# A change to a kernel

A Trainium2 kernel in raw Bass. Each change is traced through the code before it is run; then its result is given, and at the end why.

## The inputs

The reference program's inputs, by name, type and shape:

~~~text
x: float32 [32, 128, 256]
ctx_1024: float32 [32, 128, 256]
mask_BxS2_bf1: bool [32, 128]
L0_attn_w_ln1: float32 [256]
L0_attn_w_ln2: float32 [256]
L0_attn_W_qkvz: float32 [256, 3072]
L0_attn_W_ba: float32 [256, 16]
L0_attn_conv_w: float32 [2048, 4]
L0_attn_dt_bias: float32 [8]
L0_attn_A_log: float32 [8]
L0_attn_gate_norm_w: float32 [128]
L0_attn_W_out: float32 [1024, 256]
L0_attn_W_router: float32 [256, 8]
L0_attn_W_gate_e: float32 [8, 256, 128]
L0_attn_W_up_e: float32 [8, 256, 128]
L0_attn_W_down_e: float32 [8, 128, 256]
L0_xattn_Wq: float32 [256, 256]
L0_xattn_bq: float32 [256]
L0_xattn_Wk: float32 [256, 256]
L0_xattn_bk: float32 [256]
L0_xattn_Wv: float32 [256, 256]
L0_xattn_bv: float32 [256]
L0_xattn_Wo: float32 [256, 256]
L0_xattn_bo: float32 [256]
L0_ffn_col_emb: float32 [16, 256]
L0_ffn_gate_w1: float32 [256, 128]
L0_ffn_gate_b1: float32 [128]
L0_ffn_gate_w2: float32 [128, 16]
L0_ffn_gate_b2: float32 [16]
L0_ffn_W_cols: float32 [16, 256, 64]
L0_ffn_b_cols: float32 [16, 64]
L0_ffn_proj_w: float32 [1024, 256]
L0_ffn_proj_b: float32 [256]
L0_ffn_ln_g: float32 [256]
L0_ffn_ln_b: float32 [256]
~~~

## The kernel

This version passes the check below. Parts that the changes do not touch are left out, as marked.

~~~python
from contextlib import ExitStack
import numpy as np
import concourse.bass as bass
import concourse.mybir as mybir
F32 = mybir.dt.float32
BF16 = mybir.dt.bfloat16
U8 = mybir.dt.uint8
U32 = mybir.dt.uint32
ALU = mybir.AluOpType
ACT = mybir.ActivationFunctionType
AX_X = mybir.AxisListType.X
P = 128
D = 256
KC = D // P
# ... lines 15 to 20 left out
NEXP = 8
# ... lines 22 to 28 left out
FILL = 1e8 * HD ** 0.5
CONST = {}
_at = 0
for _name, _width in (("ident", P), ("upto", P), ("later", P), ("below", P),
# ... lines 33 to 37 left out
def constants():
# ... lines 39 to 43 left out
    put("ident", (p == f) * 1.0)
# ... lines 45 to 60 left out
        self.sem = ctx.enter_context(nc.semaphore(name))
# ... lines 62 to 64 left out
        return (self.sem, n * self.per if c == self.per else n * self.per - (self.per - c))
def first(n):
    return isinstance(n, int) and n == 1
ORDER = dict(
# ... lines 69 to 85 stand in the diff
def build(nc, x_d, ctx_d, mask_d, const_d, spread_d, wqkvz_d, wba_d, convw_d, ln12_d, dt_d, alog_d, gnw_d, wout_d,
          wr_d, wg_d, wu_d, wd_d, wq_d, wk_d, wv_d, wo_d, bq_d, bk_d, bv_d, bo_d, ce_d, w1_d, b1_d, w2_d, b2_d,
          wc_d, bc_d, wp_d, bp_d, lng_d, lnb_d, out_d):
    B = x_d.shape[0]
    with ExitStack() as ctx:
        def sb(name, shape, dt=F32):
            return ctx.enter_context(nc.sbuf_tensor(name, shape, dt))
        def sig(name, per=1):
            return Signal(ctx, nc, name, per)
# ... lines 95 to 103 left out
        wr = sb("wr", [P, KC, NEXP])
        wg = sb("wg", [P, KC, NEXP * P])
        wu = sb("wu", [P, KC, NEXP * P])
        wd = sb("wd", [P, NEXP, D])
        wq = sb("wq", [P, KC, 4 * P])
        wk = sb("wk", [P, KC, 4 * P])
        wv = sb("wv", [P, KC, D])
        wo = sb("wo", [P, 2, D])
        bq = sb("bq", [P, 4])
        bk = sb("bk", [P, 4])
        rows = sb("rows", [P, 5, D])
        BV, BO, BP, LG, LB = range(5)
# ... lines 116 to 132 left out
        ident = con("ident")
# ... lines 134 to 171 left out
        core = u
        hmid = sb("hmid", [P, D])
        xh = sb("xh", [P, D])
        cin = sb("cin", [P, D])
        m_u8 = sb("m_u8", [P, P], U8)
        madj = sb("madj", [P, P])
        cT = sb("cT", [P, KC, P])
# ... lines 179 to 182 left out
        x2T = sb("x2T", [P, KC, P])
        rl = sb("rl", [P, NEXP])
# ... lines 185 to 188 left out
        r12 = sb("r12", [P, 2, NEXP])
        route = sb("route", [P, NEXP])
        y1p = sb("y1p", [P, D])
# ... lines 192 to 196 left out
        y1T = sb("y1T", [P, KC, P])
        qT = sb("qT", [P, 4, P])
        kT = sb("kT", [P, 4, P])
        smax = sb("smax", [P, NH])
        nmax = sb("nmax", [P, NH])
        esum = sb("esum", [P, NH])
        rinv = sb("rinv", [P, NH])
        prob = sb("prob", [P, 4, 4, P])
# ... lines 205 to 211 stand in the diff
        y2 = sb("y2", [P, D])
        y2pb = sb("y2pb", [P, D])
        y2lb = sb("y2lb", [P, D])
# ... lines 215 to 217 left out
        gc, gcw, coreT = sg, act_, sg
# ... lines 219 to 228 left out
        y3g = x2
        y4 = sb("y4", [P, D])
        yout = sb("yout", [P, D])
# ... lines 232 to 237 stand in the diff
        PAIRS = ((slice(0, BLK), slice(BLK, 2 * BLK)), (slice(2 * BLK, 3 * BLK), slice(3 * BLK, P)))
        def quad(bank):
            return bank[:, :].rearrange("p (a b) -> p a b", b=P)
# ... lines 241 to 269 left out
        coreT_ps, coreT_ok, out_ps, h_ok, xh_ok = sig("coreT_ps", 2), sig("coreT_ok", 2), sig("out_ps"), sig("h_ok"), sig("xh_ok")
        cT_ps, cT_ok, madj_ok, k_ps, v_ps, k_ok, v_ok = (sig("cT_ps"), sig("cT_ok"), sig("madj_ok"), sig("k_ps"),
                                                         sig("v_ps"), sig("k_ok"), sig("v_ok"))
# ... lines 273 to 280 stand in the diff
        probT_ps, pTa_ok, pTv_ok = sig("probT_ps", 4), sig("probT_act", 2), sig("probT_dve", 2)
        sum_ps, pv_ps, rsum_ok, ao_ok, xo_ps = sig("sum_ps"), sig("pv_ps"), sig("rsum_ok"), sig("ao_ok"), sig("xo_ps")
        y2b_ok, rx_ok, y2T_ps, y2T_ok = sig("y2b_ok", 2), sig("rx_ok", 3), sig("y2T_ps"), sig("y2T_ok")
# ... lines 284 to 288 left out
        loads_b = [(wout, wout_d), (gnw, gnw_d), (wr, wr_d), (wg, wg_d), (wu, wu_d), (wd, wd_d), (wq, wq_d), (wk, wk_d), (wv, wv_d),
                   (bq, bq_d), (bk, bk_d), (w1, w1_d), (w2, w2_d), (wc, wc_d), (bc, bc_d), (wp, wp_d), (b1, b1_d)]
# ... lines 291 to 301 left out
        def heads(t, half):
            return t[:, 4 * half:4 * half + 4, :]
# ... lines 304 to 356 left out
        def _(pe):
            mm, tr = nc.tensor.matmul, nc.tensor.transpose
# ... lines 359 to 363 left out
            def qkv(n, g):
                bank, block = GROUPS[g]
# ... lines 366 to 400 left out
            def values(n, half):
# ... lines 402 to 406 left out
            def exponents(n, half):
# ... lines 408 to 411 left out
                bank = (0, 3)[half]
                pe.wait_ge(*(gseg_ok, gsegb_ok)[half](n))
                mm(A[bank][:, :], ident_bf[:, :], below_bf[:, :], start=True, stop=False)
                mm(A[bank][:, :], con("later"), heads(gseg, half), start=False, stop=True).then_inc(decay_ps.sem, 1)
# ... lines 416 to 447 left out
            def a_pa(n):
# ... lines 449 to 460 left out
            def a_mt(n):
                pe.wait_ge(*zfull_ok(n)).then_inc(pe_passed.sem, 1)
                for h in range(HV):
                    last = mm(A[0][TOP, 64 * h:64 * h + 64], zfull[TOP, h, TOP], kkT[TOP, h, BOT], start=True, stop=True)
                last.then_inc(carry_ps.sem, 1)
            def solve_w(n, half):
                pe.wait_ge(*carry_ok(n))
                pe.wait_ge(*u_ok(n, 1 + half)).then_inc(pe_passed.sem, 1)
                for b in range(4):
                    h = 4 * half + b
                    last = mm(A[(0, 3)[half]][BOT, b * P:(b + 1) * P], carryT[:, h, :], u[TOP, h, :], start=True, stop=True)
                last.then_inc(w_ps.sem, 1)
            def score_z(n, half):
# ... lines 474 to 476 left out
                for b in range(4):
                    h = 4 * half + b
                    last = mm(A[1 + half][:, b * P:(b + 1) * P], zfull[:, h, :], scoreT[:, h, :], start=True, stop=True)
                last.then_inc(sz_ps.sem, 1)
            def read(n, half):
                pe.wait_ge(*sz_ok(n, 1 + half))
                pe.wait_ge(*w_ok(n, 1 + half))
                for b in range(4):
                    h = 4 * half + b
                    last = mm(A[1 + half][:, b * P:(b + 1) * P], szT[:, h, :], u[:, h, :], start=True, stop=True)
                last.then_inc(o_ps.sem, 1)
            def core_T(n, half):
# ... lines 489 to 491 left out
                for b in range(4):
                    last = tr(Bk[half][:, b * P:(b + 1) * P], core[:, 4 * half + b, :], ident)
                last.then_inc(coreT_ps.sem, 1)
            def project(n, half):
# ... lines 496 to 498 left out
                for h in range(4 * half, 4 * half + 4):
                    last = mm(Bk[3][:, 0:D], coreT[:, h, :], wout[:, h, :], start=(h == 0), stop=(h == HV - 1))
                if half == 1:
                    last.then_inc(out_ps.sem, 1)
            def b_cT(n):
                pe.wait_ge(*c_loaded(n))
                for c in range(KC):
                    last = tr(Bk[0][:, c * P:(c + 1) * P], cin[:, c * P:(c + 1) * P], ident)
                last.then_inc(cT_ps.sem, 1)
            def b_v(n):
# ... lines 509 to 511 left out
                for c in range(KC):
                    last = mm(Bk[2][:, 0:D], cT[:, c, :], wv[:, c, :], start=(c == 0), stop=(c == KC - 1))
                last.then_inc(v_ps.sem, 1)
            def b_x2T(n):
                pe.wait_ge(*x2_ok(n))
                for c in range(KC):
                    last = tr(Bk[3][:, c * P:(c + 1) * P], x2[:, c * P:(c + 1) * P], ident)
                last.then_inc(x2T_ps.sem, 1)
            def b_router(n):
                pe.wait_ge(*x2T_ok(n))
                for c in range(KC):
                    last = mm(Bk[0][:, 0:NEXP], x2T[:, c, :], wr[:, c, :], start=(c == 0), stop=(c == KC - 1))
                last.then_inc(rl_ps.sem, 1)
            def gate_up(n, i):
                w, half, bank = ((wg, 0, 1), (wu, 0, 2), (wg, 1, 3), (wu, 1, 0))[i]
                if i == 1:
# ... lines 528 to 553 stand in the diff
                pe.wait_ge(*yn(n))
                for c in range(KC):
                    last = tr(Bk[0][:, c * P:(c + 1) * P], y1[:, c * P:(c + 1) * P], ident)
                last.then_inc(y1T_ps.sem, 1)
            def b_q(n):
# ... lines 559 to 565 stand in the diff
                pe.wait_ge(*q_ok(n))
                pe.wait_ge(*k_ok(n))
                for b in range(4):
                    for j in range(4):
                        r = slice(32 * j, 32 * j + 32)
                        last = mm(Bk[j][:, b * P:(b + 1) * P], qT[r, b, :], kT[r, b, :], start=True, stop=True)
                        if b == 3:
                            last.then_inc(s_ps.sem, 1)
            def prob_T(n, b):
                pe.wait_ge(*prob_ok(n, b + 1))
                for j in range(4):
                    last = tr(Bk[b][:, j * P:(j + 1) * P], prob[:, b, j, :], ident)
                last.then_inc(probT_ps.sem, 1)
            def c_R(n):
                pe.wait_ge(*pTv_ok(n, 1))
                pe.wait_ge(*rexp_ok(n))
                for b in range(2):
                    last = tr(Bk[1][:, b * P:(b + 1) * P], rexp[:, b, :], ident)
                last.then_inc(sum_ps.sem, 1)
            def c_pv(n):
                pe.wait_ge(*pTa_ok(n, 2))
                pe.wait_ge(*pTv_ok(n, 2)).then_inc(pe_passed.sem, 1)
                for b in range(4):
                    for j in range(4):
                        o, c = b // 2, b % 2
                        last = mm(Bk[0][32 * j:32 * j + 32, o * P:(o + 1) * P], vpad[:, 4 * o + j, HD * c:HD * c + 32],
                                  probT[:, j, b, :], start=(c == 0), stop=(c == 1))
                last.then_inc(pv_ps.sem, 1)
            def c_xo(n):
                pe.wait_ge(*ao_ok(n))
                for b in range(2):
                    last = mm(Bk[2][:, 0:D], aoT[:, b, :], wo[:, b, :], start=(b == 0), stop=(b == 1))
                last.then_inc(xo_ps.sem, 1)
            def c_y2T(n):
                pe.wait_ge(*c_yn(n, 1))
                for c in range(KC):
                    last = tr(Bk[3][:, c * P:(c + 1) * P], y2[:, c * P:(c + 1) * P], ident)
                last.then_inc(y2T_ps.sem, 1)
            def c_h(n):
                pe.wait_ge(*y2T_ok(n))
                for c in range(KC):
                    last = mm(Bk[0][:, 0:P], w1[:, c, :], y2T[:, c, :], start=(c == 0), stop=(c == KC - 1))
                last.then_inc(hg_ps.sem, 1)
                for c in range(KC):
                    mm(Bk[1][:, 0:NCOL], y2T[:, c, :], cenT[:, c, :], start=(c == 0), stop=(c == KC - 1))
            def columns(n, half):
                for b in range(4):
                    o = (4 * half + b) * P
                    for c in range(KC):
                        last = mm(Bk[2 + half][:, b * P:(b + 1) * P], wc[:, c, o:o + P], y2T[:, c, :],
                                  start=(c == 0), stop=(c == KC - 1))
                last.then_inc(c_ps.sem, 1)
            def c_lg(n):
                pe.wait_ge(*hT_ok(n))
                mm(Bk[1][:, 32:32 + NCOL], hT[:, :], w2[:, :], start=True, stop=True).then_inc(lg_ps.sem, 1)
            def c_wT(n):
                pe.wait_ge(*lchain(n, 5))
                tr(Bk[0][0:NCOL, 0:P], onehot[:, :], ident).then_inc(wT_ps.sem, 1)
            def c_spread(n):
                pe.wait_ge(*wT_ok(n))
                for half in range(2):
                    for b in range(4):
                        o = (4 * half + b) * P
                        last = mm(Bk[half][:, b * P:(b + 1) * P], spread_bf[:, o:o + P], wT[:, :], start=True, stop=True)
                    last.then_inc(wb_ps.sem, 1)
            def mix(n, half):
                pe.wait_ge(*gcw_ok(n, 1 + half))
                for b in range(4 * half, 4 * half + 4):
                    last = mm(Bk[2][:, 0:D], gcw[:, b, :], wp[:, b, :], start=(b == 0), stop=(b == 7))
# ... lines 635 to 639 left out
            for c in range(KC):
                last = tr(Bk[1][:, c * P:c * P + NCOL], cen[:, c * P:(c + 1) * P], const[0:NCOL, 0:NCOL])
            last.then_inc(ce_ps.sem, 1)
            pe.wait_ge(prep.sem, PREP)
            def before_b():
                pe.wait_ge(w_b.sem, W_B)
            steps = dict(a_xT=a_xT, a_ba=a_ba, a_ss=a_ss, a_st=a_st, a_kk=a_kk, a_qk=a_qk, a_pa=a_pa, a_pb=a_pb, a_mt=a_mt, b_cT=b_cT, b_v=b_v, b_x2T=b_x2T,
                         b_router=b_router, b_k=b_k, b_y1T=b_y1T, b_q=b_q, c_s=c_s, c_R=c_R, c_pv=c_pv, c_xo=c_xo, c_y2T=c_y2T, c_h=c_h,
# ... lines 648 to 654 stand in the diff
                for i in range(4):
                    steps[f"{name}{i}"] = lambda n, f=f, i=i: f(n, i)
            for name, count, f in (("a_la", 4, level_a), ("a_lb", 4, level_b)):
                for k in range(count):
# ... lines 659 to 662 left out
        def _(act):
# ... lines 664 to 667 left out
            def a_xT(n):
                act.wait_ge(*xnT_ps(n))
                fn(xnT[:, :, :], A[0][:, 0:D], ACT.Copy).then_inc(xnT_ok.sem, 1)
            def qkv(n, g):
                bank, block = GROUPS[g]
                act.wait_ge(*qkv_ps(n, g + 1))
                fn(ypad[:, block:block + 4, TAPS - 1:], quad(A[bank]), ACT.Copy).then_inc(y_ok.sem, 1)
                for b in range(4):
                    c = block + b
                    fn(acc[:, c, :], A[bank][:, b * P:(b + 1) * P], ACT.Copy, scale=convw[:, c, TAPS - 1:TAPS])\
                        .then_inc(tap_last.sem, 1)
            def zgate(n, half):
                act.wait_ge(*z_ps(n, 1 + half))
                fn(heads(zs, half), quad(A[1 + half]), ACT.Silu).then_inc(zs_ok.sem, 1)
            def a_ba(n):
                act.wait_ge(*ba_ps(n))
                fn(ba[:, :], A[0][:, D:D + 2 * HV], ACT.Copy).then_inc(ba_ok.sem, 1)
# ... lines 685 to 693 left out
            def a_st(n):
                act.wait_ge(*ss_ps(n))
                fn(ssT, A[3][:, 0:2 * P].rearrange("p (e t) -> p e t", t=P), ACT.Copy).then_inc(ssT_ok.sem, 1)
            def a_ln(n):
# ... lines 698 to 700 left out
                fn(gate[:, LNP, :], gate[:, EABS, :], ACT.Ln, bias=ones[:, 0:1]).then_inc(eln.sem, 1)
            def exponents(n, half):
                act.wait_ge(*decay_ps(n, 1 + half))
                fn(heads(decay, half), quad(A[(0, 3)[half]]), ACT.Exp).then_inc(decay_ok.sem, 1)
            def a_zf(n):
                act.wait_ge(*z_ok(n))
                for b in range(NBLK):
                    r = slice(BLK * b, BLK * (b + 1))
                    fn(zfull[r, :, r], zblk[r, :, :], ACT.Copy)
            def a_zo(n):
                act.wait_ge(*join_ps(n))
                for up, low in PAIRS:
                    last = fn(zfull[low, :, up], A[3][low, 0:HV * BLK].rearrange("p (h c) -> p h c", c=BLK), ACT.Copy,
                              scale=-1.0)
                last.then_inc(zfull_ok.sem, 1)
            def a_mt(n):
                act.wait_ge(*carry_ps(n))
                fn(carryT, A[0][TOP, :].rearrange("p (h c) -> p h c", c=64), ACT.Copy).then_inc(carry_ok.sem, 1)
            def score_z(n, half):
                act.wait_ge(*sz_ps(n, 1 + half))
                fn(heads(szT, half), quad(A[1 + half]), ACT.Copy).then_inc(sz_ok.sem, 1)
# ... lines 722 to 727 left out
            def core_T(n, half):
                act.wait_ge(*coreT_ps(n, 1 + half))
                fn(heads(coreT, half), quad(Bk[half]), ACT.Copy).then_inc(coreT_ok.sem, 1)
            def b_cT(n):
                act.wait_ge(*cT_ps(n))
                fn(cT[:, :, :], Bk[0][:, 0:D], ACT.Copy).then_inc(cT_ok.sem, 1)
            def b_sum(n):
                act.wait_ge(*h_ok(n))
                fn(junk_b[:, :], hmid[:, :], ACT.Square, accum_out=st_b[:, 0:1]).then_inc(h_sumsq.sem, 1)
            def b_x2T(n):
                act.wait_ge(*x2T_ps(n))
                fn(x2T[:, :, :], Bk[3][:, 0:D], ACT.Copy).then_inc(x2T_ok.sem, 1)
            def b_rl(n):
                act.wait_ge(*rl_ps(n))
                fn(rl[:, :], Bk[0][:, 0:NEXP], ACT.Copy).then_inc(rl_ok.sem, 1)
            def expert_silu(n, half):
                act.wait_ge(*gu_ps(n, 1 + 2 * half))
                fn(heads(sg, half), quad(Bk[(1, 3)[half]]), ACT.Silu).then_inc(sg_ok.sem, 1)
# ... lines 746 to 761 stand in the diff
                for b in range(4):
                    s = 8 * (b // 2) + 2 * j + b % 2
                    last = fn(prob[:, j, b, :], Bk[j][:, b * P:(b + 1) * P], ACT.Exp, scale=HD ** -0.5,
                              bias=nmax[:, 4 * j + b:4 * j + b + 1], accum_out=esum[:, s:s + 1])
                last.then_inc(prob_ok.sem, 1)
            def prob_T(n, i):
                act.wait_ge(*probT_ps(n, 2 * i + 1))
                fn(probT[:, 2 * i, :, :], quad(Bk[2 * i]), ACT.Copy).then_inc(pTa_ok.sem, 1)
            def c_R(n):
                act.wait_ge(*sum_ps(n))
                fn(rsum, Bk[1][:, 0:D].rearrange("p (a b) -> p a b", b=P), ACT.Copy).then_inc(rsum_ok.sem, 1)
            def a_seg(n):
                act.wait_ge(*gates(n, 7))
                for h in range(4, HV):
                    last = fn(gseg[:, h, :], con("upto"), ACT.Copy, scale=gate[:, G, h:h + 1])
                last.then_inc(gsegb_ok.sem, 1)
            def c_y2T(n):
                act.wait_ge(*y2T_ps(n))
                fn(y2T[:, :, :], Bk[3][:, 0:D], ACT.Copy).then_inc(y2T_ok.sem, 1)
            def c_h(n):
                act.wait_ge(*hg_ps(n))
                fn(hT[:, :], Bk[0][:, 0:P], ACT.Gelu, bias=b1[:, 0:1]).then_inc(hT_ok.sem, 1)
            def columns(n, half):
                act.wait_ge(*c_ps(n, 1 + half))
                for b in range(4):
                    last = fn(gc[:, 4 * half + b, :], Bk[2 + half][:, b * P:(b + 1) * P], ACT.Gelu,
                              bias=bc[:, 4 * half + b:4 * half + b + 1])
# ... lines 789 to 792 left out
            def c_te(n):
                act.wait_ge(*lchain(n, 6))
                fn(lg[:, LTE, :], lg[:, LOGIT, :], ACT.Tanh, scale=0.5, bias=lsm[:, 1:2]).then_inc(ltanh.sem, 1)
            def c_wT(n):
                act.wait_ge(*wT_ps(n))
                fn(wT[:, :], Bk[0][0:NCOL, 0:P], ACT.Copy).then_inc(wT_ok.sem, 1)
# ... lines 799 to 803 left out
            act.wait_ge(filled.sem, FILLS)
            act.wait_ge(prep.sem, PREP)
            steps = dict(a_sum=a_sum, a_xT=a_xT, a_ba=a_ba, a_sq=a_sq, a_st=a_st, a_ln=a_ln, a_zf=a_zf, a_zo=a_zo, a_mt=a_mt, a_seg=a_seg, c_R=c_R, b_cT=b_cT,
# ... lines 807 to 813 stand in the diff
            for name, f in (("a_qkv", qkv), ("a_mix", silu), ("c_exp", exps)):
                for i in range(4):
                    steps[f"{name}{i}"] = lambda n, f=f, i=i: f(n, i)
            run(steps, ORDER["act"], act, before_b)
        @block.vector
        def _(dve):
            tt, ts, stt = nc.vector.tensor_tensor, nc.vector.tensor_scalar, nc.vector.scalar_tensor_tensor
            def a_xn(n):
                dve.wait_ge(*x_rstd(n))
                dve.wait_ge(*x_loaded(n))
                stt(xn[:, :], xin[:, :], st_a[:, 2:3], ln12[:, 0, :], ALU.mult, ALU.mult).then_inc(x_norm.sem, 1)
            def taps(n, g, k):
                if k == 0:
                    dve.wait_ge(*y_ok(n, g + 1))
                for b in range(4):
# ... lines 829 to 833 left out
                    stt(acc[:, c, :], ypad[:, c, k:k + P], convw[:, c, k:k + 1], acc[:, c, :],
                        ALU.mult, ALU.add).then_inc(conv.sem, 1)
            def a_ss(n):
                dve.wait_ge(*st_ps(n))
                ts(sse[:, :].rearrange("p (q e) -> p q e", e=2),
                   A[3][:, 2 * P:4 * P].rearrange("p (e q r) -> p q e r", q=4, r=32)[:, :, :, 0], EPS_RMS, None, ALU.add).then_inc(sse_ok.sem, 1)
            def values(n, half):
# ... lines 841 to 844 left out
                tt(heads(u, half), quad(A[1 + half]), cols(irk[:, 4 * half:4 * half + 4], P), ALU.mult)\
                    .then_inc(u_ok.sem, 1)
            def times_decay(out, bank):
                return tt(out[:, :, :].rearrange("p (a b) f -> p a b f", b=2),
                          quad(bank).unsqueeze(2).to_broadcast([P, 4, 2, P]),
# ... lines 850 to 857 left out
            def a_init(n):
                dve.wait_ge(*kkT_ok(n))
                dve.wait_ge(*kscale(n))
                for b in range(NBLK):
                    r = slice(BLK * b, BLK * (b + 1))
                    last = tt(diag[r, :, :], kkT[r, :, r], cols(ckk[r, :], BLK), ALU.mult)
# ... lines 864 to 867 left out
                tt(zinit[:, :, :], diagT[:, :, :], pairc[:, :, :], ALU.mult).then_inc(init_ok.sem, 1)
                dve.wait_ge(*init_ok(n, 3))
                for half in range(2):
                    tt(heads(zblk, half), heads(zinit, half), heads(eyec, half), ALU.add).then_inc(z_ok.sem, 1)
                for half in range(2):
                    dve.wait_ge(*z_ok(n, 1 + half))
                    nc.vector.transpose(heads(xblk, half), heads(zblk, half)).then_inc(x_ok.sem, 1)
            def product(half):
                return A_LEVEL[half][:, 4 * half * BLK:4 * (half + 1) * BLK].rearrange("p (h c) -> p h c", c=BLK)
            def level_a(n, k, half):
                o = CONST["levels"][0] + BLK * k
                dve.wait_ge(*la_ps(n, 2 * k + 1 + half))
                tt(heads(ablk, half), product(half), const[:, o:o + BLK].unsqueeze(1).to_broadcast([P, 4, BLK]),
                   ALU.mult).then_inc(a_ok.sem, 1)
            def level_b(n, k, half):
                dve.wait_ge(*lb_ps(n, 2 * k + 1 + half))
                tt(heads(zblk, half), heads(zblk, half), product(half), ALU.subtract).then_inc(z_ok.sem, 1)
                dve.wait_ge(*z_ok(n, 2 * k + 3 + half))
                nc.vector.transpose(heads(xblk, half), heads(zblk, half)).then_inc(x_ok.sem, 1)
            def a_pa(n):
# ... lines 888 to 890 left out
            def solve_w(n, half):
                dve.wait_ge(*w_ps(n, 1 + half))
                tt(u[BOT, 4 * half:4 * half + 4, :], u[BOT, 4 * half:4 * half + 4, :], quad(A[(0, 3)[half]])[BOT, :, :],
                   ALU.subtract).then_inc(w_ok.sem, 1)
            def core_(n, half):
                dve.wait_ge(*o_scale(n, 6 + 4 * half))
                for h in range(4 * half, 4 * half + 4):
                    last = stt(core[:, h, :], A[1 + half][:, (h % 4) * P:(h % 4 + 1) * P], ostat[:, OSC, h:h + 1],
                               zs[:, h, :], ALU.mult, ALU.mult)
                last.then_inc(core_ok.sem, 1)
            def b_hid(n):
                dve.wait_ge(*out_ps(n))
                dve.wait_ge(*x_res(n))
                tt(hmid[:, :], xres[:, :], Bk[3][:, 0:D], ALU.add).then_inc(h_ok.sem, 1)
            def stats(n, k, y):
                done, base = (c_bn, 2 * k - 2) if k else (ln_bn, 0)
                nc.vector.bn_stats(bn[:, k, :], y[:, :]).then_inc(done.sem, 1)
                dve.wait_ge(*done(n, base + 1)).then_inc(dve_passed.sem, 1)
                nc.vector.bn_aggr(mv[:, k, :], bn[:, k, :]).then_inc(done.sem, 1)
            def normalize(n, k, out, y):
                dve.wait_ge(*(c_rstd(n, 2 * k) if k else ln_rstd(n)))
                return ts(out[:, :], y[:, :], mv[:, k, 0:1], lnv[:, k, 1:2], ALU.subtract, ALU.mult)
            def b_v(n):
                dve.wait_ge(*v_ps(n))
                v, bias = (t.rearrange("p (o c j d) -> p o c j d", o=2, c=2, j=4) for t in (Bk[2][:, 0:D], rows[:, BV, :]))
                for c in range(2):
                    last = tt(vpad[:, :, 2 * HD * c:2 * HD * c + HD].rearrange("p (o j) d -> p o j d", o=2), v[:, :, c, :, :],
                              bias[:, :, c, :, :], ALU.add)
                last.then_inc(v_ok.sem, 1)
            def b_x2(n):
                dve.wait_ge(*h_rstd(n))
                stt(x2[:, :], hmid[:, :], st_b[:, 2:3], ln12[:, 1, :], ALU.mult, ALU.mult).then_inc(x2_ok.sem, 1)
            def b_top(n):
                dve.wait_ge(*rl_ok(n)).then_inc(dve_passed.sem, 1)
                nc.vector.max(top8[:, :], rl[:, :]).then_inc(top_ok.sem, 1)
                dve.wait_ge(*top_ok(n, 1)).then_inc(dve_passed.sem, 1)
                nc.vector.max_index(idx8[:, :], top8[:, :], rl[:, :]).then_inc(top_ok.sem, 1)
# ... lines 928 to 952 stand in the diff
            def smaxes(n, b):
                dve.wait_ge(*s_ps(n, b + 1))
                nc.vector.tensor_reduce(smax[:, 4 * b:4 * b + 4], quad(Bk[b]), AX_X, ALU.max).then_inc(smax_ok.sem, 1)
# ... lines 956 to 958 left out
            def prob_T(n, i):
                dve.wait_ge(*probT_ps(n, 2 * i + 2))
                nc.vector.tensor_copy(probT[:, 2 * i + 1, :, :], quad(Bk[2 * i + 1])).then_inc(pTv_ok.sem, 1)
# ... lines 962 to 968 left out
            def c_ao(n):
                dve.wait_ge(*rsum_ok(n))
                dve.wait_ge(*pv_ps(n))
                tt(aoT, rsum, Bk[0][:, 0:D].rearrange("p (a b) -> p a b", b=P), ALU.mult).then_inc(ao_ok.sem, 1)
            def c_sum2(n):
                dve.wait_ge(*xo_ps(n))
                dve.wait_ge(*y1b_ok(n))
                tt(y2p[:, :], y1b[:, :], Bk[2][:, 0:D], ALU.add).then_inc(c_ysum.sem, 1)
                dve.wait_ge(*c_ysum(n, 1))
                stats(n, 1, y2p)
            def c_y2(n):
                normalize(n, 1, y2, y2p).then_inc(c_yn.sem, 1)
            def c_lb(n):
                dve.wait_ge(*lg_ps(n))
                tt(lg[:, LBIAS, :], Bk[1][:, 32:32 + NCOL], b2[:, :], ALU.add).then_inc(lb_ok.sem, 1)
            def c_route(n):
                dve.wait_ge(*lsig(n))
                dve.wait_ge(*rx_ok(n))
                stt(lg[:, LOGIT, :], Bk[1][:, 0:NCOL], rx[:, 2:3], lg[:, LSIG, :], ALU.mult, ALU.add)\
# ... lines 988 to 997 left out
            def c_weight(n):
                dve.wait_ge(*ltanh(n, 2))
                ts(lg[:, LNUM, :], lg[:, LTE, :], 1.0, None, ALU.add).then_inc(lchain.sem, 1)
                ts(lg[:, LDEN, :], lg[:, LTE, :], -1.0, 1.0, ALU.mult, ALU.add).then_inc(lchain.sem, 1)
# ... lines 1002 to 1004 left out
                nc.vector.tensor_tensor_reduce(out=lg[:, LEXP, :], in0=lg[:, LNUM, :], in1=lrec[:, :], scale=1.0,
                                               scalar=0.0, op0=ALU.mult, op1=ALU.add, accum_out=lsm[:, 2:3])\
# ... lines 1007 to 1009 left out
            def gated(n, half):
                dve.wait_ge(*wb_ps(n, 1 + half))
                dve.wait_ge(*gc_ok(n, 1 + half))
                tt(heads(gcw, half), heads(gc, half), quad(Bk[half]), ALU.mult).then_inc(gcw_ok.sem, 1)
            def c_sum3(n):
# ... lines 1015 to 1017 left out
                stt(y3p[:, :], Bk[2][:, 0:D], lsm[:, 3:4], y2pb[:, :], ALU.mult, ALU.add).then_inc(c_ysum.sem, 1)
                dve.wait_ge(*c_ysum(n, 2))
                stats(n, 2, y3p)
            def c_y3(n):
                normalize(n, 2, y3, y3p).then_inc(c_yn.sem, 1)
                dve.wait_ge(*c_yn(n, 2))
                tt(y3g[:, :], y3[:, :], rows[:, LG, :], ALU.mult).then_inc(y3_ok.sem, 1)
                dve.wait_ge(*y3_ok(n, 1))
                tt(y4[:, :], y3g[:, :], y2lb[:, :], ALU.add).then_inc(y3_ok.sem, 1)
                dve.wait_ge(*y3_ok(n, 2))
                stats(n, 3, y4)
# ... lines 1029 to 1034 left out
            ts(ln12[:, :, :], ln12[:, :, :], 1.0, None, ALU.add).then_inc(prep.sem, 1)
            nc.vector.tensor_copy(ident_bf[:, :], ident).then_inc(prep.sem, 1)
            nc.vector.tensor_copy(quad(below_bf), con("below").unsqueeze(1).to_broadcast([P, 4, P])).then_inc(prep.sem, 1)
# ... lines 1038 to 1043 left out
            for c in range(KC):
                nc.vector.tensor_copy(cenT[:, c, :], Bk[1][:, c * P:c * P + NCOL]).then_inc(prep.sem, 1)
            dve.wait_ge(prep.sem, PREP)
            def before_b():
# ... lines 1048 to 1057 stand in the diff
            for name, f in (("c_max", smaxes),):
                for i in range(4):
                    steps[f"{name}{i}"] = lambda n, f=f, i=i: f(n, i)
            for name, count, f in (("a_la", 4, level_a), ("a_lb", 4, level_b)):
# ... lines 1062 to 1069 left out
        def _(pool):
            tt, ts = nc.gpsimd.tensor_tensor, nc.gpsimd.tensor_scalar
            def power(out, base):
                return tt(out, base, nhalf[:, 0:base.shape[-1]], ALU.pow)
            def a_x(n):
                pool.wait_ge(*x_loaded(n))
                pool.wait_ge(*x_sumsq(n)).then_inc(pool_passed.sem, 1)
                ts(st_a[:, 1:2], st_a[:, 0:1], 1.0 / D, EPS_RMS, ALU.mult, ALU.add).then_inc(x_rstd.sem, 1)
                pool.wait_ge(*x_rstd(n, 1))
                power(st_a[:, 2:3], st_a[:, 1:2]).then_inc(x_rstd.sem, 1)
            def a_xr(n):
                if not first(n):
                    pool.wait_ge(*xh_ok(n - 1)).then_inc(pool_passed.sem, 1)
                ts(xres[:, :], xin[:, :], 1.0, 0.0, ALU.mult, ALU.add).then_inc(x_res.sem, 1)
            def a_ga(n):
                pool.wait_ge(*ba_ok(n))
                tt(gate[:, ADT, :], ba[:, HV:2 * HV], dtb[:, :], ALU.add).then_inc(gates.sem, 1)
                pool.wait_ge(*gates(n, 1)).then_inc(pool_passed.sem, 1)
                ts(gate[:, SPM, :], gate[:, ADT, :], 0.0, 0.0, ALU.max, ALU.add).then_inc(gates.sem, 1)
                ts(gate[:, MINA, :], gate[:, ADT, :], 0.0, 0.0, ALU.min, ALU.add).then_inc(gates.sem, 1)
                pool.wait_ge(*gates(n, 3))
                tt(gate[:, NABS, :], gate[:, MINA, :], gate[:, SPM, :], ALU.subtract).then_inc(gates.sem, 1)
                pool.wait_ge(*tb_ok(n)).then_inc(pool_passed.sem, 1)
                ts(gate[:, BETA, :], gate[:, TB, :], 0.5, 0.5, ALU.mult, ALU.add).then_inc(gates.sem, 1)
            def pairs(ap):
                return ap.rearrange("p (a b) -> p a b", b=HV // HK)
            def a_sc(n):
# ... lines 1097 to 1101 left out
                tt(pairs(krb[:, :]), pairs(gate[:, BETA, :]), rk, ALU.mult).then_inc(kscale.sem, 1)
                pool.wait_ge(*kscale(n, 1))
                tt(pairs(ckk[:, :]), pairs(krb[:, :]), rk, ALU.mult).then_inc(kscale.sem, 1)
                tt(pairs(irk[:, :]), cols(sse[:, HK:2 * HK], HV // HK), rk, ALU.mult).then_inc(kscale.sem, 1)
                pool.wait_ge(*kscale(n, 2)).then_inc(pool_passed.sem, 1)
                scale = cols(ckk[:, :], BLK)
                tt(eyec[:, :, :], con("eye_blocks").unsqueeze(1).to_broadcast([P, HV, BLK]), scale, ALU.mult)\
                    .then_inc(kscale.sem, 1)
                tt(pairc[:, :, :], con("level1").unsqueeze(1).to_broadcast([P, HV, BLK]), scale, ALU.mult)\
                    .then_inc(kscale.sem, 1)
            def a_g(n):
                pool.wait_ge(*eln(n))
                tt(gate[:, SP, :], gate[:, SPM, :], gate[:, LNP, :], ALU.add).then_inc(gates.sem, 1)
                pool.wait_ge(*gates(n, 6))
                tt(gate[:, G, :], gate[:, SP, :], negA[:, :], ALU.mult).then_inc(gates.sem, 1)
# ... lines 1117 to 1120 left out
            def a_rq(n):
                ts(ostat[:, RQS, 0:HK], rqk[:, 0:HK], DK ** -0.5, 0.0, ALU.mult, ALU.add).then_inc(o_scale.sem, 1)
                pool.wait_ge(*o_scale(n, 1))
                rq = cols(ostat[:, RQS, 0:HK], HV // HK)
                tt(pairs(ostat[:, RQ2, :]), rq, rq, ALU.mult).then_inc(o_scale.sem, 1)
            def out_scale(n, half):
# ... lines 1127 to 1129 left out
                tt(ostat[:, OM, h], ostat[:, OSS, h], ostat[:, RQ2, h], ALU.mult).then_inc(o_scale.sem, 1)
                pool.wait_ge(*o_scale(n, done + 1)).then_inc(pool_passed.sem, 1)
                ts(ostat[:, OV, h], ostat[:, OM, h], 1.0 / P, EPS_RMS, ALU.mult, ALU.add).then_inc(o_scale.sem, 1)
# ... lines 1133 to 1137 left out
            def b_xh(n):
                pool.wait_ge(*h_ok(n))
                tt(xh[:, :], hmid[:, :], xres[:, :], ALU.add).then_inc(xh_ok.sem, 1)
            def b_mask(n):
                pool.wait_ge(*m_loaded(n)).then_inc(pool_passed.sem, 1)
                ts(madj[:, :], m_u8[:, :], con("mask_row"), None, ALU.add).then_inc(madj_ok.sem, 1)
            def b_rs(n):
                pool.wait_ge(*h_sumsq(n)).then_inc(pool_passed.sem, 1)
                ts(st_b[:, 1:2], st_b[:, 0:1], 1.0 / D, EPS_RMS, ALU.mult, ALU.add).then_inc(h_rstd.sem, 1)
                pool.wait_ge(*h_rstd(n, 1))
                power(st_b[:, 2:3], st_b[:, 1:2]).then_inc(h_rstd.sem, 1)
            def b_rd(n):
                pool.wait_ge(*top_ok(n))
                tt(rmix[:, 0:1], top8[:, 0:1], top8[:, 1:2], ALU.subtract).then_inc(routing.sem, 1)
            def b_rt(n):
                pool.wait_ge(*rtanh(n)).then_inc(pool_passed.sem, 1)
                for i, sign in enumerate((0.5, -0.5)):
                    ts(rmix[:, 2 + i:3 + i], rmix[:, 1:2], sign, 0.5, ALU.mult, ALU.add).then_inc(routing.sem, 1)
                pool.wait_ge(*routing(n, 3)).then_inc(pool_passed.sem, 1)
                for i in range(2):
                    ts(r12[:, i, :], const[:, CONST["iota"][0]:CONST["iota"][0] + NEXP], idxf[:, i:i + 1],
                       rmix[:, 2 + i:3 + i], ALU.is_equal, ALU.mult).then_inc(routing.sem, 1)
                pool.wait_ge(*routing(n, 5))
                tt(route[:, :], r12[:, 0, :], r12[:, 1, :], ALU.add).then_inc(routing.sem, 1)
            def rstd(n, k):
                stat, done, base = (c_bn, c_rstd, 2 * k - 2) if k else (ln_bn, ln_rstd, 0)
                pool.wait_ge(*stat(n, base + 2)).then_inc(pool_passed.sem, 1)
                ts(lnv[:, k, 0:1], mv[:, k, 1:2], 1.0, EPS_LN, ALU.mult, ALU.add).then_inc(done.sem, 1)
                pool.wait_ge(*done(n, base + 1))
                power(lnv[:, k, 1:2], lnv[:, k, 0:1]).then_inc(done.sem, 1)
            def b_y1b(n):
                pool.wait_ge(*yn(n))
                tt(y1b[:, :], y1[:, :], rows[:, BO, :], ALU.add).then_inc(y1b_ok.sem, 1)
# ... lines 1171 to 1177 left out
            def c_y2b(n):
                pool.wait_ge(*c_yn(n, 1))
                for out, row in ((y2pb, BP), (y2lb, LB)):
                    tt(out[:, :], y2[:, :], rows[:, row, :], ALU.add).then_inc(y2b_ok.sem, 1)
            def c_sig(n):
                pool.wait_ge(*ltanh(n, 1)).then_inc(pool_passed.sem, 1)
                ts(lg[:, LSIG, :], lg[:, LTANH, :], 0.5, 0.5, ALU.mult, ALU.add).then_inc(lsig.sem, 1)
# ... lines 1185 to 1194 left out
            tt(ce_stat[:, 2:3], ce_stat[:, 1:2], nhalf[0:NCOL, 0:1], ALU.pow).then_inc(ce_rnorm.sem, 1)
# ... lines 1196 to 1198 left out
            steps = dict(a_x=a_x, a_ga=a_ga, a_sc=a_sc, a_g=a_g, a_rq=a_rq, a_osc0=lambda n: out_scale(n, 0),
                         a_osc1=lambda n: out_scale(n, 1), a_xr=a_xr, b_xh=b_xh, b_mask=b_mask, b_rs=b_rs, b_rd=b_rd,
                         b_rt=b_rt, b_y1b=b_y1b, c_rx=c_rx, c_y2b=c_y2b, c_sig=c_sig)
# ... lines 1202 to 1204 left out
def kernel(**inputs):
# ... lines 1206 to 1224 left out
    arrays = dict(
# ... lines 1226 to 1231 left out
        wd=a["W_down_e"].transpose(1, 0, 2),
        wq=head_rows(a["Wq"]), wk=head_rows(a["Wk"]), wv=rows_first(a["Wv"].T), wo=rows_first(padded_heads(a["Wo"].T)),
        bq=head_bias(a["bq"], 1.0), bk=head_bias(a["bk"], FILL), bv=a["bv"], bo=a["bo"],
# ... lines 1235 to 1247 left out
~~~

## The check

Each version is built for the chip and then run in the instruction-level simulator with its race detector on. The run must end, and the outputs must be finite and agree with the reference within bounds. A version can fail by a data race, a semaphore race, a deadlock, NaN or inf, wrong values, a read of memory that it has not written, or a refusal by the build. The simulator fills memory that was never written with NaN and refuses most reads of bytes that still belong to an earlier tile. The race detector takes semaphore waits and drains, with what follows from them, as order. Queue order serves between TensorE's matmuls and transposes, except in the row-tile case below; on another engine it does not order a compute instruction's write after an earlier compute instruction's read, whatever the distance. It also counts as data races, when nothing orders them, two engines on one PSUM bank and 32-partition quadrant, reads included; two matmuls from different row tiles of one tiling mode into one bank and quadrant; and two Pool instructions in which different Q7 cores both read or both write the same 16 partitions, the cores being counted from each operand's start partition. A wait on an engine's compute instruction covers its earlier compute instructions. Most reads of SBUF or PSUM bytes last written under another tensor's name are refused, padding included.

## Change 1, to the kernel above

~~~diff
--- before.py
+++ after.py
@@ -69,17 +69,17 @@
     pe="c_s a_xT a_ba a_qkv0 c_pT0 a_qkv1 c_pT1 c_pT2 c_pT3 c_R c_pv a_qkv2 c_xo a_qkv3 a_z0 "
        "c_y2T a_z1 c_h c_c0 a_ss a_st a_kk a_qk c_lg c_c1 a_dec0 c_wT a_dec1 c_spread c_pj0 c_pj1 b_oT0 b_oT1 b_w0 "
        "b_w1 b_cT a_la00 a_la01 a_lb00 b_v a_lb01 b_x2T a_la10 a_la11 b_router b_gu0 a_lb10 "
-       "a_lb11 b_gu1 a_la20 a_la21 a_vT0 a_lb20 a_lb21 b_gu2 b_gu3 a_vT1 a_la30 a_la31 b_aT0 b_aT1 a_lb30 "
+       "a_lb11 b_gu1 a_la20 a_la21 a_vT0 a_lb20 a_lb21 b_gu2 b_gu3 a_vT1 a_la30 a_la31 a_lb30 "
        "b_dn0 a_lb31 b_dn1 a_pa b_k a_pb b_y1T a_mt a_sz0 a_sz1 b_q a_w0 a_w1 a_o0 a_o1".split(),
     act="a_sum c_exp0 a_xT c_exp1 c_exp2 c_exp3 c_pT0 a_ba c_pT1 a_qkv0 c_R a_qkv1 a_qkv2 a_qkv3 a_mix0 c_y2T "
        "a_z0 a_z1 a_mix1 a_sq a_st a_ln c_h c_c0 c_lt a_seg c_c1 c_wT a_dec0 a_dec1 c_te b_oT0 b_oT1 b_cT "
-       "b_sum b_x2T b_rl a_mix2 b_sg0 b_rt b_sg1 a_mix3 b_aT0 b_aT1 a_zf a_zo b_y1T a_mt "
+       "b_sum b_x2T b_rl a_mix2 b_sg0 b_rt b_sg1 a_mix3 a_zf a_zo b_y1T a_mt "
        "a_sz0 a_sz1 b_q a_o0 a_o1".split(),
     dve="c_max0 a_xn c_max1 c_max2 c_max3 c_pT0 c_pT1 c_rec a_conv00 c_ao a_conv01 a_conv02 a_conv10 c_sum2 "
        "a_conv11 c_y2 a_conv12 a_ss c_lb c_route c_gc0 c_gc1 a_lower c_weight a_score c_sum3 a_init c_y3 "
        "a_la00 a_la01 c_y4 b_hid a_conv20 b_v b_x2 a_lb00 a_lb01 a_conv21 a_la10 a_la11 a_conv22 a_lb10 b_top "
        "a_lb11 a_conv30 a_la20 a_la21 a_conv31 a_lb20 a_lb21 a_conv32 b_act0 b_act1 a_u0 a_la30 a_la31 a_u1 "
-       "a_lb30 a_lb31 b_sum1 a_pa b_y1 b_k a_w0 a_w1 a_core0 a_core1".split(),
+       "a_lb30 a_lb31 b_ys0 b_ys1 a_pa b_y1 b_k a_w0 a_w1 a_core0 a_core1".split(),
     pool="a_x a_ga c_ln1 c_rx c_y2b a_g c_sig a_sc a_rq c_ln2 c_ln3 b_rs b_xh a_xr b_rd b_rt b_mask b_ln0 "
        "a_osc0 a_osc1 b_y1b".split(),
 )
@@ -205,7 +205,6 @@
         probT = sb("probT", [P, 4, 4, P])
         flat = prob[:, :, :, :].rearrange("p a b f -> p (a b) f")
         sg, act_ = flat[:, 0:NEXP, :], flat[:, NEXP:2 * NEXP, :]
-        actT = probT[:, 0:2, :, :].rearrange("p a b f -> p (a b) f")
         rsum, aoT, rexp = prob[:, 0, 0:2, :], prob[:, 1, 0:2, :], prob[:, 2, 0:2, :]
         spread_in = flat[0:NCOL, 0:8, :].rearrange("p a f -> p (a f)")
         y2p = sb("y2p", [P, D])
@@ -232,6 +231,7 @@
         ce, ce_junk, cen = yout[0:NCOL, :], junk_b[0:NCOL, :], y4[0:NCOL, :]
         A = [ctx.enter_context(nc.psum_tensor(f"bank_a{i}", [P, 512], F32)) for i in range(4)]
         Bk = [ctx.enter_context(nc.psum_tensor(f"bank_b{i}", [P, 512], F32)) for i in range(4)]
+        DOWN = (1, 1, 2, 2, 3, 3, 0, 0)
         GROUPS = ((2, HK), (1, 0), (3, 2 * HK), (0, 3 * HK))
         A_LEVEL = (A[0], A[3])
         TOP, BOT = slice(0, 64), slice(64, P)
@@ -273,8 +273,8 @@
         h_sumsq, h_rstd, x2_ok, x2T_ps, x2T_ok = sig("h_sumsq"), sig("h_rstd", 2), sig("x2_ok"), sig("x2T_ps"), sig("x2T_ok")
         rl_ps, rl_ok, gu_ps, sg_ok = sig("rl_ps"), sig("rl_ok"), sig("gu_ps", 4), sig("sg_ok", 2)
         top_ok, rtanh, routing = sig("top_ok", 3), sig("rtanh"), sig("routing", 6)
-        act_ok, actT_ps, actT_ok, down_ps = sig("act_ok", 2), sig("actT_ps", 2), sig("actT_ok", 2), sig("down_ps")
-        ysum, yn, ln_bn, ln_rstd = sig("ysum", 1), sig("yn"), sig("ln_bn", 2), sig("ln_rstd", 2)
+        act_ok, down_ps = sig("act_ok", 2), sig("down_ps", 8)
+        ysum, yn, ln_bn, ln_rstd = sig("ysum", 8), sig("yn"), sig("ln_bn", 2), sig("ln_rstd", 2)
         c_ysum, c_yn, c_bn, c_rstd = sig("c_ysum", 2), sig("c_yn", 2), sig("c_bn", 6), sig("c_rstd", 6)
         y1b_ok, y1T_ps, y1T_ok, q_ps, q_ok = sig("y1b_ok"), sig("y1T_ps"), sig("y1T_ok"), sig("q_ps"), sig("q_ok")
         s_ps, smax_ok, nmax_ok, prob_ok = sig("s_ps", 4), sig("smax_ok", 4), sig("nmax_ok", 4), sig("prob_ok", 4)
@@ -528,26 +528,23 @@
                     pe.wait_ge(*v_ok(n))
                 if i == 3:
                     pe.wait_ge(*rl_ok(n))
-                for c in range(KC):
-                    last = mm(Bk[bank][:, :], x2T[:, c, :], w[:, c, 512 * half:512 * half + 512],
-                              start=(c == 0), stop=(c == KC - 1))
+                for b in range(4):
+                    o = (4 * half + b) * P
+                    for c in range(KC):
+                        last = mm(Bk[bank][:, b * P:(b + 1) * P], w[:, c, o:o + P], x2T[:, c, :],
+                                  start=(c == 0), stop=(c == KC - 1))
                 last.then_inc(gu_ps.sem, 1)
-            def act_T(n, half):
-                bank = (1, 3)[half]
+            def down(n, half):
                 pe.wait_ge(*act_ok(n, 1 + half))
                 for b in range(4):
-                    last = tr(Bk[bank][:, b * P:(b + 1) * P], act_[:, 4 * half + b, :], ident)
-                last.then_inc(actT_ps.sem, 1)
-            def down(n, half):
-                pe.wait_ge(*actT_ok(n, 1 + half))
-                for e in range(4 * half, 4 * half + 4):
-                    last = mm(Bk[2][:, 0:D], actT[:, e, :], wd[:, e, :], start=(e == 0), stop=(e == NEXP - 1))
-                if half == 1:
-                    last.then_inc(down_ps.sem, 1)
+                    e = 4 * half + b
+                    mm(Bk[DOWN[e]][:, D * (b % 2):D * (b % 2) + D], act_[:, e, :], wd[:, e, :], start=True, stop=True)\
+                        .then_inc(down_ps.sem, 1)
             def b_k(n):
+                pe.wait_ge(*ysum(n, 2))
                 for b in range(4):
                     for c in range(KC):
-                        last = mm(Bk[3][:, b * P:(b + 1) * P], wk[:, c, b * P:(b + 1) * P], cT[:, c, :],
+                        last = mm(Bk[1][:, b * P:(b + 1) * P], wk[:, c, b * P:(b + 1) * P], cT[:, c, :],
                                   start=(c == 0), stop=(c == KC - 1))
                 last.then_inc(k_ps.sem, 1)
             def b_y1T(n):
@@ -559,7 +556,7 @@
                 pe.wait_ge(*y1T_ok(n))
                 for b in range(4):
                     for c in range(KC):
-                        last = mm(Bk[1][:, b * P:(b + 1) * P], wq[:, c, b * P:(b + 1) * P], y1T[:, c, :],
+                        last = mm(Bk[3][:, b * P:(b + 1) * P], wq[:, c, b * P:(b + 1) * P], y1T[:, c, :],
                                   start=(c == 0), stop=(c == KC - 1))
                 last.then_inc(q_ps.sem, 1)
             def c_s(n):
@@ -648,7 +645,7 @@
                          c_lg=c_lg, c_wT=c_wT, c_spread=c_spread)
             for name, f in (("a_z", zgate), ("a_vT", values), ("a_dec", exponents), ("a_w", solve_w),
                             ("a_sz", score_z), ("a_o", read), ("b_oT", core_T), ("b_w", project),
-                            ("b_aT", act_T), ("b_dn", down), ("c_c", columns), ("c_pj", mix)):
+                            ("b_dn", down), ("c_c", columns), ("c_pj", mix)):
                 for half in range(2):
                     steps[f"{name}{half}"] = lambda n, f=f, half=half: f(n, half)
             for name, f in (("a_qkv", qkv), ("b_gu", gate_up), ("c_pT", prob_T)):
@@ -746,16 +743,13 @@
             def b_rt(n):
                 act.wait_ge(*routing(n, 1))
                 fn(rmix[:, 1:2], rmix[:, 0:1], ACT.Tanh, scale=0.5).then_inc(rtanh.sem, 1)
-            def act_T(n, half):
-                act.wait_ge(*actT_ps(n, 1 + half))
-                fn(heads(actT, half), quad(Bk[(1, 3)[half]]), ACT.Copy).then_inc(actT_ok.sem, 1)
             def b_y1T(n):
                 act.wait_ge(*y1T_ps(n))
                 fn(y1T[:, :, :], Bk[0][:, 0:D], ACT.Copy).then_inc(y1T_ok.sem, 1)
             def b_q(n):
                 act.wait_ge(*q_ps(n))
                 for b in range(4):
-                    last = fn(qT[:, b, :], Bk[1][:, b * P:(b + 1) * P], ACT.Identity, bias=bq[:, b:b + 1])
+                    last = fn(qT[:, b, :], Bk[3][:, b * P:(b + 1) * P], ACT.Identity, bias=bq[:, b:b + 1])
                 last.then_inc(q_ok.sem, 1)
             def exps(n, j):
                 act.wait_ge(*nmax_ok(n, j + 1))
@@ -807,7 +801,7 @@
                          b_sum=b_sum, b_x2T=b_x2T, b_rl=b_rl, b_rt=b_rt, b_y1T=b_y1T, b_q=b_q, c_y2T=c_y2T, c_h=c_h,
                          c_lt=c_lt, c_te=c_te, c_wT=c_wT)
             for name, f in (("a_z", zgate), ("a_dec", exponents), ("a_sz", score_z), ("a_o", read),
-                            ("b_oT", core_T), ("b_sg", expert_silu), ("b_aT", act_T), ("c_pT", prob_T),
+                            ("b_oT", core_T), ("b_sg", expert_silu), ("c_pT", prob_T),
                             ("c_c", columns)):
                 for half in range(2):
                     steps[f"{name}{half}"] = lambda n, f=f, half=half: f(n, half)
@@ -928,25 +922,27 @@
                 dve.wait_ge(*top_ok(n, 2))
                 nc.vector.tensor_copy(idxf[:, :], idx8[:, 0:2]).then_inc(top_ok.sem, 1)
             def routed(n, half):
-                dve.wait_ge(*routing(n))
                 dve.wait_ge(*gu_ps(n, 2 + 2 * half))
                 dve.wait_ge(*sg_ok(n, 1 + half))
+                tt(heads(act_, half), heads(sg, half), quad(Bk[(2, 0)[half]]), ALU.mult).then_inc(act_ok.sem, 1)
+            def weighted(n, half):
+                dve.wait_ge(*routing(n))
+                dve.wait_ge(*xh_ok(n))
                 for b in range(4):
                     e = 4 * half + b
-                    last = stt(act_[:, e, :], Bk[(2, 0)[half]][:, b * P:(b + 1) * P], route[:, e:e + 1], sg[:, e, :],
-                               ALU.mult, ALU.mult)
-                last.then_inc(act_ok.sem, 1)
-            def b_sum1(n):
-                dve.wait_ge(*down_ps(n))
-                dve.wait_ge(*xh_ok(n))
-                tt(y1p[:, :], xh[:, :], Bk[2][:, 0:D], ALU.add).then_inc(ysum.sem, 1)
-                dve.wait_ge(*ysum(n, 1))
-                stats(n, 0, y1p)
+                    dve.wait_ge(*down_ps(n, e + 1))
+                    if e:
+                        dve.wait_ge(*ysum(n, e))
+                    stt(y1p[:, :], Bk[DOWN[e]][:, D * (b % 2):D * (b % 2) + D], route[:, e:e + 1], y1p[:, :] if e else xh[:, :],
+                        ALU.mult, ALU.add).then_inc(ysum.sem, 1)
+                if half == 1:
+                    dve.wait_ge(*ysum(n, NEXP))
+                    stats(n, 0, y1p)
             def b_k(n):
                 dve.wait_ge(*k_ps(n))
                 dve.wait_ge(*madj_ok(n))
                 for b in range(4):
-                    last = stt(kT[:, b, :], Bk[3][:, b * P:(b + 1) * P], bk[:, b:b + 1], madj[:, :], ALU.add, ALU.mult)
+                    last = stt(kT[:, b, :], Bk[1][:, b * P:(b + 1) * P], bk[:, b:b + 1], madj[:, :], ALU.add, ALU.mult)
                 last.then_inc(k_ok.sem, 1)
             def b_y1(n):
                 normalize(n, 0, y1, y1p).then_inc(yn.sem, 1)
@@ -1048,10 +1044,10 @@
                 dve.wait_ge(w_b.sem, W_B)
                 ts(wout[:, :, :], wout[:, :, :], gnw[:, 0:1], None, ALU.mult).then_inc(wout_ok.sem, 1)
             steps = dict(a_xn=a_xn, a_ss=a_ss, a_lower=a_lower, a_score=a_score, a_init=a_init, a_pa=a_pa, b_hid=b_hid, c_rec=c_rec, b_v=b_v,
-                         b_x2=b_x2, b_top=b_top, b_sum1=b_sum1, b_k=b_k, b_y1=b_y1, c_ao=c_ao, c_sum2=c_sum2,
+                         b_x2=b_x2, b_top=b_top, b_k=b_k, b_y1=b_y1, c_ao=c_ao, c_sum2=c_sum2,
                          c_y2=c_y2, c_lb=c_lb, c_route=c_route, c_weight=c_weight, c_sum3=c_sum3, c_y3=c_y3,
                          c_y4=c_y4)
-            for name, f in (("a_u", values), ("a_w", solve_w), ("a_core", core_), ("b_act", routed), ("c_pT", prob_T),
+            for name, f in (("a_u", values), ("a_w", solve_w), ("a_core", core_), ("b_act", routed), ("b_ys", weighted), ("c_pT", prob_T),
                             ("c_gc", gated)):
                 for half in range(2):
                     steps[f"{name}{half}"] = lambda n, f=f, half=half: f(n, half)
~~~

### Trace

1. The hunks, in order.
- ORDER: `b_aT0 b_aT1` leave the PE and ACT lists; on DVE `b_sum1` becomes `b_ys0 b_ys1`.
- SBUF: `actT`, a view of `probT`, is removed.
- Banks: `DOWN = (1, 1, 2, 2, 3, 3, 0, 0)` is added.
- Semaphores: `actT_ps` and `actT_ok` go; `down_ps` counts 8 per round instead of 1, and `ysum` 8 instead of 1.
- `gate_up`: the weights become stationary and x2T moving; output goes in 128-column blocks of banks 1, 2, 3, 0.
- `act_T` is removed; `down` makes one complete matmul per expert into half a bank, with one increment each.
- `b_k` moves from bank 3 to bank 1 with a new wait `ysum(n, 2)`; `b_q` moves from bank 1 to bank 3, on the ACT side too.
- DVE: `routed` drops the route factor and the routing wait; `weighted` replaces `b_sum1`; the step tables follow.

2. Does the arithmetic survive? A matmul gives `lhsT.T @ rhs`. With `w[:, c, o:o + P]` as lhsT and `x2T[:, c, :]` as rhs, block b of half h holds expert e = 4h+b as [hidden 128, tokens 128]. `sg` and `act_` keep that orientation. `down` uses `act_[:, e, :]` as lhsT, contracting hidden with `wd[:, e, :]`, which gives [tokens, 256]. `route[:, e:e + 1]` is per token, hence per partition, and scaling after the projection equals scaling before it. The sum starts from `xh`. The values agree.

3. Accumulation flags. Each gate_up block opens with start at c=0 and closes at c=1 before the next block starts in that bank, so clearing the bits of a finished block loses nothing. In `down` every matmul has `start=True, stop=True`, and the halves are columns 0:256 and 256:512 of a 512-column bank. Clearing bits leaves data in place, as the Trainium skill's PSUM page states. The sums are safe.

4. Does `down` overwrite a bank still being read? e0..e3 go to banks 1 and 2 after `act_ok(n, 1)`. DVE's `routed(n, 0)` read bank 2 and had waited for `sg_ok(n, 1)`, after ACT read bank 1. For half 1, `act_ok(n, 2)` covers ACT's read of bank 3 and DVE's read of bank 0 likewise. These writes are ordered.

5. Does DVE read a bank into which PE still writes? `weighted` does `dve.wait_ge(*down_ps(n, e + 1))` and then reads `Bk[DOWN[e]]`. The matmul of e+1 goes to the same bank whenever e is even. First trip, n=1, half 0: for e=0 the wait is down_ps >= 1, read of bank 1 columns 0:256, while PE's e=1 matmul writes bank 1 columns 256:512. That wait alone does not cover e=1.

6. Something earlier may cover it. DVE's list has `a_lb30 a_lb31 b_ys0`, and `level_b(n, 3, 1)` waits `lb_ps(n, 8)`. PE's list has `a_lb30 b_dn0 a_lb31 b_dn1`. The PE step `a_lb31` stands after all four matmuls of `b_dn0`, and a wait on it covers the earlier PE instructions. So at n=1 e0..e3 are complete before `b_ys0` begins, and half 0 is there ordered by the `lb_ps` wait.

7. Does the same cover half 1? `b_dn1` comes after `a_lb31` on PE, so the `lb_ps` wait does not reach it. At n=1, e=4 DVE waits `down_ps` >= 5 and `ysum` >= 4, the second being DVE's own count. PE's e=4 matmul increments down_ps to 5; its next instruction, with no wait, is e=5 into `Bk[3][:, 256:512]`. DVE meanwhile reads `Bk[3][:, 0:256]` over all 128 partitions. The next PE steps, `a_pa` and `b_k`, come later still, and DVE's `a_pa` comes after `b_ys1`.
No printed line orders the e=5 write against the e=4 read: PE awaits nothing from DVE between e=4 and e=5, and DVE awaits count 5, not 6. Disjoint columns do not help; the PSUM page says any two engines on one bank and quadrant collide at any address. This is a PSUM conflict.

8. The last pair repeats it: e=6 waits `down_ps` >= 7 and reads bank 0 columns 0:256, while e=7 writes bank 0 columns 256:512. Across e=5 and e=6 the banks differ (3 and 0), so that step is clean. In a later round, n=2, the thresholds are 8+5 and 8+7, with the same gap.

9. Could timing close it? DVE must do four `stt` in `b_ys0` first, each waiting on the previous, and PE may have finished e=5 by then if `act_ok(n, 2)` was met long before, which is so, since `b_act1` precedes `b_ys0` on DVE. That makes a physical overlap unlikely but is no order: the detector takes waits and drains, and neither relates e=5 to the e=4 read.

10. The moved banks. `b_k` writes bank 1 after `ysum(n, 2)`, so e=0 and e=1 have been read there; their writes are PE's own. `b_q` writes bank 3 after `y1T_ok`, which follows `yn`, which follows all eight sums. `b_y1T` into bank 0 waits `yn`. In the next round `c_s` waits `q_ok` and `k_ok`, and DVE's bank-2 reads precede `yn`. All ordered.

11. Deadlock? `b_k` on PE needs `ysum` 2 from `b_ys0`, which needs `b_dn0` and PE's `a_lb31`, both earlier on PE. `b_ys1` needs `b_dn1`, also earlier. `routing` comes from Pool's `b_rt`, whose inputs `top_ok` and `rtanh` come before these steps. No cycle appears.

12. Removed waits and operands. The `routing` wait moves to `weighted`, before the first read of `route`; `xh_ok` stays there. Each in-place `stt` on `y1p` waits the previous `ysum`, and `stats` waits count 8. The `stt` has one PSUM tensor and a [P, 1] scalar, which is legal. With `actT` gone, nothing printed still reads it. Waits of left-out steps such as `a_pa` are not visible and are not relied on.

13. Weighing: the arithmetic, flags, moved banks and waits hold. The fault found is step 7: the e=4 read against the e=5 write in bank 3, and e=6 against e=7 in bank 0, unordered in every round on every schedule. The forecast is that the race detector reports a PSUM bank conflict between PE's `down` and DVE's `weighted`.

Verdict before the run: it fails with a data race (chance of passing: 7 in 100).

### Result

The version failed with a data race.

~~~text
PsumBankConflict: PSUM bank conflict (core 0): DVE READ(bank_b3) and the earlier PE WRITE(bank_b3) both use PSUM bank 7, partitions 0-31, and nothing orders them: the earlier instruction is PE instruction #772 and engine DVE is only synchronized with PE instructions through #771.
Prior Instruction I-1289 :  PE Matmult out=[dt.float32@bank_b3_set+256:[[512, 128], [1, 256]]] in=[dt.float32@wd_set+1280:[[2048, 128], [1, 256]], dt.float32@prob_set+1664:[[2048, 128], [1, 128]]] start_tensor_calc=True stop_tensor_calc=True tile_size=(128, 128) tile_position=(0, 0)  update:S[down_ps]++1
Current Instruction I-26920 : DVE TensorScalarPtr wait:S[ysum]>=4 out=[dt.float32@y1p_set:[[256, 128], [1, 256]]] in=[dt.float32@bank_b3_set:[[512, 128], [1, 256]], dt.float32@route_set+4:[[8, 128], [1, 1]], dt.float32@y1p_set:[[256, 128], [1, 256]]] op0=AluOpType.mult reverse0=False op1=AluOpType.add reverse1=False apply_transpose=False is_tensor_scalar_addr=False is_scalar_tensor_tensor=True is_tensor_tensor_scan=False negate_second_output=False  update:S[ysum]++1
~~~

## Trying a fix

Step 7 found it: `I-1289` is the e=5 matmul into `bank_b3_set+256`, PE #772; `I-26920` is DVE's e=4 read, synchronized through #771. Each even read must wait for its pair's odd matmul. The same wait line also cures bank 0, step 8.

~~~diff
--- before.py
+++ after.py
@@ -931,5 +931,5 @@
                 for b in range(4):
                     e = 4 * half + b
-                    dve.wait_ge(*down_ps(n, e + 1))
+                    dve.wait_ge(*down_ps(n, e + 2 - b % 2))
                     if e:
                         dve.wait_ge(*ysum(n, e))
~~~

The waits become 2, 2, 4, 4, 6, 6, 8, 8, so both matmuls of a bank precede either read of it. The count never exceeds 8, and PE issues all four matmuls of a half after one `act_ok` wait, so no cycle arises. PE's next writes to these banks wait for `ysum` or `yn`. The remaining risk is an order through the removed `act_T` steps that a left-out line needed. Chance of passing: 88 in 100.

The patched version passed the check.

The run confirms that the wait on the pair's odd matmul closes the conflicts in banks 3 and 0; the patched version was not run on a chip. The patch cures the fault and keeps the whole change. At n=1 the raised count for experts 0 and 2 is likely redundant, since by step 6 the `lb_ps` wait already orders their reads there.

## Why change 1 failed

The deciding rule, from the check and the PSUM page of the Trainium skill, is that two engines on one bank and quadrant collide even at disjoint columns.

A chip is exposed too: by the PSUM page an overlap raises `PSUM_COLLISION` and spoils reads. Whether the two would overlap in time was not run; DVE's earlier work may hide it.

The version before the change kept one sum in bank 2 and raised `down_ps` only on its last matmul.

The trace in hindsight. The forecast was right, and step 7 decided it.

Step 6 leans on the PE body of `a_lb31`, which is left out: it takes the `lb_ps` count of 8 as raised there. The message fits, since the first conflict reported is expert 4 and not expert 0.

Step 9 calls an overlap unlikely, which is a guess about timing; the result settles only that no order exists.

Step 8's second pair, experts 6 and 7 in bank 0, is not in the message, which names one conflict only. The patched version waits for 8 there, so it does not have that fault.

To carry over. When a change packs two separately signalled matmul results into one PSUM bank, check that every write by another engine into that bank and quadrant is ordered before or after each read, and not only the write of the columns that are read.
